# A change to a kernel

A Trainium2 kernel in Tile for eight cores. Each change is traced through the code before it is run; then its result is given, and at the end why.

## The inputs

From the reference program:

~~~python
kernel_name = 'mk_seq_preln_d1_jaxref_r4_b99a35'
_drawn_inputs = setup_float32
def setup_float32(seed: int=0):
    np.random.seed(seed)
    _w = jnp.asarray
    def _L0_attn_setup():
        import jax, jax.numpy as jnp
        import numpy as np
        DIM, H, KV, HD, WIN = (256, 16, 4, 64, 128)
        EPS = 1e-06
        def rmsnorm(x, w, eps=EPS):
            return x * jax.lax.rsqrt(jnp.mean(x * x, axis=-1, keepdims=True) + eps) * w
        key = jax.random.key(0)
        ks = jax.random.split(key, 7)
        B, T = (4, 512)
        s = 0.02
        return {'x': jax.random.normal(ks[0], (B, T, DIM), dtype=jnp.float32), 'wq': jax.random.normal(ks[1], (H * HD, DIM), dtype=jnp.float32) * s, 'wk': jax.random.normal(ks[2], (KV * HD, DIM), dtype=jnp.float32) * s, 'wv': jax.random.normal(ks[3], (KV * HD, DIM), dtype=jnp.float32) * s, 'wo': jax.random.normal(ks[4], (DIM, H * HD), dtype=jnp.float32) * s, 'q_norm_w': jnp.ones((HD,), dtype=jnp.float32), 'k_norm_w': jnp.ones((HD,), dtype=jnp.float32)}
    _L0_attn_in = _L0_attn_setup()
    def _L0_ffn_setup():
        import jax, jax.numpy as jnp
        import numpy as np
        key = jax.random.key(0)
        ks = jax.random.split(key, 5)
        B, S, D_in, D_out, E, R = (4, 256, 256, 256, 8, 16)
        x = jax.random.normal(ks[0], (B, S, D_in), dtype=jnp.float32)
        weight = jax.random.normal(ks[1], (D_out, D_in), dtype=jnp.float32) / np.sqrt(D_in)
        gate_w = jax.random.normal(ks[2], (E, D_in), dtype=jnp.float32) / np.sqrt(D_in)
        lora_U = jax.random.normal(ks[3], (E, R, D_in), dtype=jnp.float32) / np.sqrt(D_in)
        lora_V = jax.random.normal(ks[4], (E, D_out, R), dtype=jnp.float32) / np.sqrt(R)
        return {'x': x, 'weight': weight, 'gate_w': gate_w, 'lora_U': lora_U, 'lora_V': lora_V}
    _L0_ffn_in = _L0_ffn_setup()
    _d = {'L0_attn_x': _L0_attn_in['x'], 'L0_attn_wq': _L0_attn_in['wq'], 'L0_attn_wk': _L0_attn_in['wk'], 'L0_attn_wv': _L0_attn_in['wv'], 'L0_attn_wo': _L0_attn_in['wo'], 'L0_attn_q_norm_w': _L0_attn_in['q_norm_w'], 'L0_attn_k_norm_w': _L0_attn_in['k_norm_w'], 'L0_ffn_weight': _L0_ffn_in['weight'], 'L0_ffn_gate_w': _L0_ffn_in['gate_w'], 'L0_ffn_lora_U': _L0_ffn_in['lora_U'], 'L0_ffn_lora_V': _L0_ffn_in['lora_V']}
    _x0 = _d['L0_attn_x']
    _d['L0_attn_x'] = jax.random.normal(jax.random.fold_in(jax.random.key(0), 1), (32, 512, 256), dtype=_x0.dtype)
    del _x0
    return _d
def setup_float32(seed=0):
    import zlib
    import numpy as np
    out = dict(_drawn_inputs(seed))
    spreads = {'L0_attn_q_norm_w': (1.0, 0.6), 'L0_attn_k_norm_w': (1.0, 0.6)}
    factors = {'L0_ffn_gate_w': 3.823}
    for name, (base, spread) in spreads.items():
        noise = np.random.default_rng([zlib.crc32(name.encode()), seed]).standard_normal(out[name].shape)
        drawn = base * np.exp(spread * noise) if base else spread * noise
        out[name] = jnp.asarray(drawn.astype(out[name].dtype))
    for name, factor in factors.items():
        out[name] = (out[name] * factor).astype(out[name].dtype)
    return out
def setup_inputs():
    return {k: jnp.asarray(v).astype(jnp.bfloat16) for k, v in setup_float32(0).items()}
~~~

## The kernel

This version passes the check below.

~~~python
from concourse import mybir
import concourse.bass as bass
import concourse.tile as tile
from concourse.replica_groups import PhysicalAddress, get_dma_mask_from_physical, logical_to_physical_core_id
BF = mybir.dt.bfloat16
F32 = mybir.dt.float32
ALU = mybir.AluOpType
ACTF = mybir.ActivationFunctionType
AX = mybir.AxisListType
def input_shard_spec():
    return {"L0_attn_x": (("core_a", "core_b", "hbm"), None, None)}
def kernel(tc, ins, outs):
    nc = tc.nc
    out = outs[0]
    x = ins["L0_attn_x"]
    wq, wk, wv, wo = (ins["L0_attn_" + n] for n in ("wq", "wk", "wv", "wo"))
    qw, kw = ins["L0_attn_q_norm_w"], ins["L0_attn_k_norm_w"]
    W, G, U, V = (ins["L0_ffn_" + n] for n in ("weight", "gate_w", "lora_U", "lora_V"))
    B = 4
    from contextlib import ExitStack
    with ExitStack() as ctx:
        const = ctx.enter_context(tc.sbuf_pool(name="const", bufs=1))
        wload = ctx.enter_context(tc.sbuf_pool(name="wload", bufs=1))
        sb = ctx.enter_context(tc.sbuf_pool(name="sb", bufs=2))
        small = ctx.enter_context(tc.sbuf_pool(name="small", bufs=4))
        big = ctx.enter_context(tc.sbuf_pool(name="big", bufs=2))
        dram = ctx.enter_context(tc.tile_pool(name="dram", bufs=2, space=bass.MemoryType.DRAM))
        ps_sc = ctx.enter_context(tc.psum_pool(name="ps_sc", bufs=2))
        ps_pv = ctx.enter_context(tc.psum_pool(name="ps_pv", bufs=1))
        ps_m = ctx.enter_context(tc.psum_pool(name="ps_m", bufs=3))
        nc.scalar.preload_act_table_set("natural_log_exp_and_others")
        xb = [const.tile([128, 4, 256], BF, name=f"x{b}") for b in range(B)]
        def load_x(q, b):
            q.dma_start(out=xb[b][:], in_=x[b].rearrange("(t p) d -> p t d", p=128))
        def load2(q, name, src):
            t = wload.tile([128, 2, src.shape[1]], BF, name=name)
            q.dma_start(out=t[:], in_=src[:, :].rearrange("(c p) k -> p c k", p=128))
            return t
        wq_s = wload.tile([128, 8, 256], BF, name="wq_s")
        wqv = wq[:, :].rearrange("(p s r d) k -> s p d r k", p=2, s=2, r=4, d=64)
        load_x(nc.sync, 0)
        wk_s = load2(nc.scalar, "wk_s", wk)
        for p in range(2):
            for s in range(2):
                (nc.sync if s else nc.scalar).dma_start(
                    out=wq_s[64 * s:64 * s + 64, 4 * p:4 * p + 4], in_=wqv[s, p])
        wv_s = load2(nc.scalar, "wv_s", wv)
        load_x(nc.sync, 1)
        qw_s = const.tile([128, 1], BF, name="qw_s")
        kw_s = const.tile([128, 1], BF, name="kw_s")
        for s in range(2):
            nc.sync.dma_start(out=qw_s[64 * s:64 * s + 64, :], in_=qw[:].unsqueeze(1))
            nc.sync.dma_start(out=kw_s[64 * s:64 * s + 64, :], in_=kw[:].unsqueeze(1))
        for b in (2, 3):
            load_x(nc.sync, b)
        wo_s = load2(nc.sync, "wo_s", wo)
        W_s = load2(nc.sync, "W_s", W)
        U_s = wload.tile([128, 256], BF, name="U_s")
        nc.sync.dma_start(out=U_s[:], in_=U[:, :, :].rearrange("e r d -> (e r) d"))
        G_s = wload.tile([8, 256], BF, name="G_s")
        nc.sync.dma_start(out=G_s[:], in_=G[:, :])
        V_s = wload.tile([128, 2, 8, 16], BF, name="V_s")
        with nc.allow_non_contiguous_dma(reason="small"):
            for c in range(2):
                nc.sync.dma_start(out=V_s[:, c], in_=V[:, c * 128:(c + 1) * 128, :].rearrange("e p r -> p e r"))
        ident = const.tile([128, 128], BF, name="ident")
        nc.gpsimd.memset(ident[:], 1.0)
        nc.gpsimd.affine_select(ident[:], ident[:], pattern=[[1, 128]], compare_op=ALU.is_equal,
                                fill=0.0, base=0, channel_multiplier=-1)
        eps5 = const.tile([128, 1], F32, name="eps5")
        nc.vector.memset(eps5[:], 1e-5)
        eps6 = const.tile([128, 1], F32, name="eps6")
        nc.vector.memset(eps6[:], 1e-6)
        sel = const.tile([128, 3, 32], BF, name="sel")
        nc.vector.memset(sel[:], 0.0)
        for a in range(3):
            for s in range(2):
                nc.vector.memset(sel[64 * s:64 * s + 64, a, 2 * a + s:2 * a + s + 1], 1.0 / 64)
        V1 = const.tile([128, 16, 4, 65], BF, name="V1")
        nc.gpsimd.memset(V1[:, :, :, 64:65], 1.0)
        wqk = const.tile([128, 1], F32, name="wqk")
        nc.vector.tensor_tensor(wqk[:], qw_s[:], kw_s[:], ALU.mult)
        nc.vector.tensor_scalar(wqk[:], wqk[:], 0.125, None, ALU.mult)
        wqT = const.tile([128, 2, 8, 128], BF, name="wqT")
        wkT = const.tile([128, 2, 2, 128], BF, name="wkT")
        wvT = const.tile([128, 2, 256], BF, name="wvT")
        woT = const.tile([128, 8, 256], BF, name="woT")
        fw = const.tile([128, 2, 392], BF, name="fw")
        VT = const.tile([128, 256], BF, name="VT")
        def tposes(blocks, evict):
            ps = ps_m.tile([128, 8, 128], BF, name="pm")
            for j, blk in enumerate(blocks):
                n = blk.shape[0]
                nc.tensor.transpose(ps[:, j, :n], blk, ident[:n, :n])
            evict(ps)
        def prep_k():
            tposes([wk_s[:, c, k * 128:(k + 1) * 128] for k in range(2) for c in range(2)] +
                   [wv_s[:, c, k * 128:(k + 1) * 128] for k in range(2) for c in range(2)],
                   lambda ps: (nc.scalar.copy(wkT[:], ps[:, 0:4].rearrange("p (k c) n -> p k c n", k=2)),
                               nc.vector.tensor_copy(wvT[:].rearrange("p k (c n) -> p k c n", c=2),
                                                     ps[:, 4:8].rearrange("p (k c) n -> p k c n", k=2))))
        def prep_q():
            for k in range(2):
                tposes([wq_s[:, i, k * 128:(k + 1) * 128] for i in range(8)],
                       lambda ps: (nc.scalar.copy if k else nc.vector.tensor_copy)(wqT[:, k], ps[:]))
        def prep_rest():
            for c in range(2):
                tposes([wo_s[:, c, j * 128:(j + 1) * 128] for j in range(8)],
                       lambda ps: nc.vector.tensor_copy(woT[:, :, c * 128:(c + 1) * 128], ps[:]))
            def ev(ps):
                nc.vector.tensor_copy(fw[:, :, 0:256].rearrange("p k (c n) -> p k c n", c=2),
                                      ps[:, 0:4].rearrange("p (k c) n -> p k c n", k=2))
                nc.vector.tensor_copy(fw[:, :, 256:384], ps[:, 4:6])
                nc.vector.tensor_scalar(VT[:].rearrange("p (c n) -> p c n", c=2), ps[:, 6:8], 1.0 / 16, None, ALU.mult)
            tposes([W_s[:, c, k * 128:(k + 1) * 128] for k in range(2) for c in range(2)] +
                   [U_s[:, k * 128:(k + 1) * 128] for k in range(2)] +
                   [V_s[:, c].rearrange("p e r -> p (e r)") for c in range(2)], ev)
            tposes([G_s[:, k * 128:(k + 1) * 128] for k in range(2)],
                   lambda ps: nc.vector.tensor_copy(fw[:, :, 384:392], ps[:, 0:2, 0:8]))
        def rstd_of(dst, src, eps):
            tmp = small.tile(list(dst.shape), F32, name="lntmp")
            nc.scalar.activation(tmp[:], src, ACTF.Ln, bias=eps[:])
            nc.scalar.activation(dst, tmp[:], ACTF.Exp, scale=-0.5)
        qn = {}
        ys = {}
        MUL = ALU.mult
        ALL = [[(8, 2), (0, 4), (4, 4)]]
        HALVES = [[(8, 1), (0, 4)], [(9, 1), (4, 4)]]
        def stage_a(b, sets):
            st = small.tile([128, 4, 6], F32, name="st")
            mv = small.tile([128, 4, 2], F32, name="mv")
            rs = small.tile([128, 4], F32, name="rs")
            xn = sb.tile([128, 4, 256], BF, name="xn")
            for t in range(4):
                nc.vector.bn_stats(st[:, t], xb[b][:, t])
                nc.vector.bn_aggr(mv[:, t], st[:, t])
            rstd_of(rs[:], mv[:, :, 1], eps5)
            yield
            for t in range(4):
                nc.vector.tensor_scalar(xn[:, t], xb[b][:, t], mv[:, t, 0:1], rs[:, t:t + 1], ALU.subtract, MUL)
            yield
            xnT = sb.tile([128, 2, 512], BF, name="xnT")
            tposes([xn[:, t, k * 128:(k + 1) * 128] for k in range(2) for t in range(4)],
                   lambda ps: nc.vector.tensor_copy(xnT[:].rearrange("p k (t n) -> p k t n", t=4),
                                                    ps[:].rearrange("p (k t) n -> p k t n", k=2)))
            yield
            raw = big.tile([128, 10, 512], BF, name="raw")
            sq = big.tile([128, 10, 512], BF, name="sq", bufs=1)
            rep = big.tile([128, 10, 512], BF, name="rep")
            q = big.tile([128, 10, 512], BF, name="qn")
            qn[b] = q
            n = 0
            for runs in sets:
                for f, ln in runs:
                    for i in range(f, f + ln):
                        ps = ps_m.tile([128, 512], F32, name="pm")
                        for k in range(2):
                            w = wqT[:, k, i] if i < 8 else wkT[:, k, i - 8]
                            nc.tensor.matmul(ps[:], lhsT=w, rhs=xnT[:, k], start=k == 0, stop=k == 1)
                        (nc.vector.tensor_copy if b == 0 and n % 3 == 2 else nc.scalar.copy)(raw[:, i], ps[:])
                        (nc.gpsimd if n % 2 else nc.vector).tensor_tensor(sq[:, i], raw[:, i], raw[:, i], MUL)
                        n += 1
                        yield
                ssp = ps_m.tile([128, 512], F32, name="pm")
                for g in range(4):
                    here = [(a, f + g) for a, (f, ln) in enumerate(runs) if g < ln]
                    for a, i in here:
                        nc.tensor.matmul(ssp[32 * g:32 * g + 32], lhsT=sel[:, a], rhs=sq[:, i], start=a == here[0][0],
                                         stop=a == here[-1][0], tile_position=(0, 32 * g))
                lnss = sb.tile([128, 512], F32, name="lnss")
                nc.scalar.activation(lnss[:], ssp[:], ACTF.Ln, bias=eps6[:])
                rq = sb.tile([128, 512], BF, name="rq")
                nc.scalar.activation(rq[:], lnss[:], ACTF.Exp, scale=-0.5)
                rqd = dram.tile([128, 512], BF, name="rqd")
                nc.sync.dma_start(out=rqd[:], in_=rq[:])
                src = rqd[:].rearrange("(g a s) n -> s a g n", g=4, s=2)
                for a, (f, ln) in enumerate(runs):
                    for s in range(2):
                        nc.sync.dma_start(out=rep[64 * s:64 * s + 64, f:f + ln, :],
                                          in_=src[s, a, 0:ln].unsqueeze(0).broadcast_to((64, ln, 512)))
                yield
            for t2 in range(2):
                ps = ps_m.tile([128, 2, 256], F32, name="pm")
                for t in range(2):
                    for k in range(2):
                        nc.tensor.matmul(ps[:, t], lhsT=xnT[:, k, (2 * t2 + t) * 128:(2 * t2 + t + 1) * 128],
                                         rhs=wvT[:, k], start=k == 0, stop=k == 1)
                nc.scalar.copy(V1[:, 4 * b + 2 * t2:4 * b + 2 * t2 + 2, :, 0:64],
                               ps[:].rearrange("p t (h d) -> p t h d", h=4))
                yield
            for i in [8, 0, 1, 2, 3, 9, 4, 5, 6, 7]:
                if i >= 8:
                    nc.vector.scalar_tensor_tensor(q[:, i], raw[:, i], wqk[:], rep[:, i], MUL, MUL)
                else:
                    nc.vector.tensor_tensor(q[:, i], raw[:, i], rep[:, i], MUL)
                if i != 8:
                    yield
        def scores(b, u, p):
            q = qn[b]
            Ps = []
            for kt in ([u - 1] if u else []) + [u]:
                sc = ps_sc.tile([128, 2, 512], F32, name="sc")
                for s in range(2):
                    nc.tensor.matmul(sc[:, s], lhsT=q[64 * s:64 * s + 64, 8 + p, kt * 128:(kt + 1) * 128],
                                     rhs=q[64 * s:64 * s + 64, 4 * p:4 * p + 4, u * 128:(u + 1) * 128],
                                     start=True, stop=True)
                P = sb.tile([128, 8, 128], BF, name="P", bufs=6)
                nc.scalar.activation(P[:].rearrange("p (s h) q -> p s (h q)", s=2), sc[:], ACTF.Exp)
                if kt == u:
                    nc.gpsimd.affine_select(P[:], P[:], pattern=[[0, 8], [1, 128]], compare_op=ALU.is_ge,
                                            fill=0.0, base=0, channel_multiplier=-1)
                else:
                    nc.gpsimd.affine_select(P[:], P[:], pattern=[[0, 8], [-1, 128]], compare_op=ALU.is_gt,
                                            fill=0.0, base=0, channel_multiplier=1)
                Ps.append((kt, P))
            return Ps
        def values(b, u, p, Ps):
            if p == 0:
                ys[b, u] = sb.tile([128, 16, 64], BF, name="y", bufs=6)
            y = ys[b, u]
            for s in range(2):
                pv = ps_pv.tile([128, 4, 128], F32, name="pv")
                for h in range(4):
                    for n, (kt, P) in enumerate(Ps):
                        nc.tensor.matmul(pv[:, h, 0:65], lhsT=P[:, 4 * s + h],
                                         rhs=V1[:, 4 * b + kt, 2 * p + s], start=n == 0, stop=n == len(Ps) - 1)
                rc = small.tile([128, 4, 1], F32, name="rc")
                nc.vector.reciprocal(rc[:], pv[:, :, 64:65])
                nc.vector.tensor_tensor(y[:, 8 * p + 4 * s:8 * p + 4 * s + 4], pv[:, :, 0:64],
                                        rc[:].broadcast_to((128, 4, 64)), MUL)
        def stage_c(b, t0, t1, mine):
            n = t1 - t0
            tl = range(n)
            yT = sb.tile([128, 4, 8, 128], BF, name="yT")
            x2 = sb.tile([128, 4, 256], F32, name="x2")
            st = small.tile([128, 4, 6], F32, name="st2")
            mv = small.tile([128, 4, 2], F32, name="mv2")
            rs = small.tile([128, 4], F32, name="rs2")
            for h in range(0, n, 2):
                hl = range(h, min(h + 2, n))
                for t in hl:
                    yf = ys[b, t0 + t][:].rearrange("p h d -> p (h d)")
                    tposes([yf[:, c * 128:(c + 1) * 128] for c in range(8)],
                           lambda ps: (nc.vector.tensor_copy if t == 3 else nc.scalar.copy)(yT[:, t], ps[:]))
                    yield
                ps = ps_m.tile([128, 2, 256], F32, name="pm")
                for t in hl:
                    for c in range(8):
                        nc.tensor.matmul(ps[:, t - h], lhsT=yT[:, t, c], rhs=woT[:, c], start=c == 0, stop=c == 7)
                nc.vector.tensor_tensor(x2[:, h:hl.stop], ps[:, 0:len(hl)], xb[b][:, t0 + h:t0 + hl.stop], ALU.add)
                for t in hl:
                    nc.vector.bn_stats(st[:, t], x2[:, t])
                    nc.vector.bn_aggr(mv[:, t], st[:, t])
                yield
            rstd_of(rs[:, 0:n], mv[:, 0:n, 1], eps5)
            xn = sb.tile([128, 4, 256], BF, name="xn2")
            for t in tl:
                nc.vector.tensor_scalar(xn[:, t], x2[:, t], mv[:, t, 0:1], rs[:, t:t + 1], ALU.subtract, MUL)
            yield
            xT = sb.tile([128, 2, 4, 128], BF, name="xT2")
            tposes([xn[:, t, k * 128:(k + 1) * 128] for k in range(2) for t in tl],
                   lambda ps: nc.vector.tensor_copy(xT[:, :, 0:n], ps[:, 0:2 * n].rearrange("p (k t) n -> p k t n", k=2)))
            yield
            pg = ps_m.tile([128, 4, 8], F32, name="pm")
            for t in tl:
                for k in range(2):
                    nc.tensor.matmul(pg[:, t], lhsT=xT[:, k, t], rhs=fw[:, k, 384:392], start=k == 0, stop=k == 1)
            mx = small.tile([128, 4, 1], F32, name="mx")
            nc.vector.tensor_reduce(mx[:, 0:n], pg[:, 0:n], AX.X, ALU.max)
            gt = small.tile([128, 4, 8], F32, name="g")
            g = gt[:, 0:n]
            nc.vector.tensor_tensor(g, pg[:, 0:n], mx[:, 0:n].broadcast_to((128, n, 8)), ALU.subtract)
            nc.scalar.activation(g, g, ACTF.Exp)
            sm = small.tile([128, 4, 1], F32, name="sm")
            nc.vector.tensor_reduce(sm[:, 0:n], g, AX.X, ALU.add)
            nc.vector.reciprocal(sm[:, 0:n], sm[:, 0:n])
            nc.vector.tensor_tensor(g, g, sm[:, 0:n].broadcast_to((128, n, 8)), MUL)
            yield
            pt = ps_m.tile([128, 4, 128], F32, name="pm")
            for t in tl:
                for k in range(2):
                    nc.tensor.matmul(pt[:, t], lhsT=xT[:, k, t], rhs=fw[:, k, 256:384], start=k == 0, stop=k == 1)
            tg = sb.tile([128, 4, 128], BF, name="tg")
            nc.vector.tensor_tensor(tg[:, 0:n].rearrange("p t (e r) -> p (t e) r", e=8),
                                    pt[:, 0:n].rearrange("p t (e r) -> p (t e) r", e=8),
                                    g.rearrange("p t e -> p (t e)").unsqueeze(2).broadcast_to((128, 8 * n, 16)), MUL)
            yield
            tgT = sb.tile([128, 4, 128], BF, name="tgT")
            tposes([tg[:, t] for t in tl], lambda p2: nc.vector.tensor_copy(tgT[:, 0:n], p2[:, 0:n]))
            yield
            for h in range(0, n, 2):
                hl = range(h, min(h + 2, n))
                ps = ps_m.tile([128, 2, 256], F32, name="pm")
                for t in hl:
                    for k in range(2):
                        nc.tensor.matmul(ps[:, t - h], lhsT=xT[:, k, t], rhs=fw[:, k, 0:256], start=k == 0, stop=False)
                    nc.tensor.matmul(ps[:, t - h], lhsT=tgT[:, t], rhs=VT[:], start=False, stop=True)
                nc.vector.tensor_tensor(mine[:, t0 + h:t0 + hl.stop], ps[:, 0:len(hl)], x2[:, h:hl.stop], ALU.add)
                yield
        PIECES = [(0, 0, 4), (1, 0, 4), (2, 0, 4), (3, 0, 2), (3, 2, 4)]
        land = [dram.tile([t1 - t0, 8, 128, 256], BF, name=f"land{i}", bufs=1) for i, (b, t0, t1) in enumerate(PIECES)]
        ov = out[:, :, :].rearrange("(r b) (t p) d -> b t r p d", b=4, p=128)
        mines = [sb.tile([128, 4, 256], BF, name=f"mine{b}", bufs=1) for b in range(B)]
        cc = ctx.enter_context(tc.collective(replica_groups=[list(range(8))], shared_outs=[a[:] for a in land],
                                             sems=len(PIECES)))
        def exchange(push, pull):
            for arm in tc.SwitchCoreId([mybir.EngineType.Pool, mybir.EngineType.SP], n=256):
                rank = arm.logical % 8
                p0 = logical_to_physical_core_id(arm.logical - rank, arm.node_id_4)
                for i in push:
                    b, t0, t1 = PIECES[i]
                    if rank:
                        to = PhysicalAddress.from_phys(p0, node_id=arm.node_id_4)
                        cc.remote_dma(land[i][:, rank].rearrange("t p d -> p t d"), mines[b][:, t0:t1],
                                      remote_sem=cc.sems[i], pid=to.pnc, routing_id=to.rid,
                                      dma_engine_mask=get_dma_mask_from_physical(int(arm) % 128, p0))
                    else:
                        cc.wait_entry_barrier(synchronizes=[a[:] for a in land])
                        nc.sync.dma_start(out=ov[b, t0:t1, 0].rearrange("t p d -> p t d"), in_=mines[b][:, t0:t1])
                for i in pull:
                    b, t0, t1 = PIECES[i]
                    if rank == 0:
                        inc = sum(get_dma_mask_from_physical(logical_to_physical_core_id(arm.logical + r, arm.node_id_4), p0)
                                  .bit_count() for r in range(1, 8))
                        cc.wait_inc(cc.sems[i], inc, acquire=[land[i][:]])
                        for t in range(t0, t1):
                            nc.sync.dma_start(out=ov[b, t, 1:8], in_=land[i][t - t0, 1:8])
        def take(g, n):
            for _ in range(n):
                if next(g, g) is g:
                    return
                yield
        def chain(*gs):
            for g in gs:
                yield from g
        def mix(a, na, c):
            for _ in range((na + 1) // 2):
                yield from take(a, 2)
                yield from take(c, 1)
            yield from c
        prep_k()
        a0 = stage_a(0, HALVES)
        for _ in range(3):
            next(a0)
        prep_q()
        for _ in take(a0, 5 + 1 + 5 + 1 + 2 + 4):
            pass
        prep_rest()
        ahead = chain(a0, *(stage_a(b, ALL) for b in range(1, B)))
        pend = None
        for b in range(B):
            if b == 0:
                back = take(ahead, 44)
            elif b < B - 1:
                back = mix(ahead, 24, stage_c(b - 1, 0, 4, mines[b - 1]))
            else:
                back = stage_c(2, 0, 4, mines[2])
            for n in range(8):
                u, p = (n // 2, n % 2) if b else (n % 4, n // 4)
                Ps = scores(b, u, p)
                if pend:
                    values(*pend)
                pend = (b, u, p, Ps)
                if b == B - 1:
                    if n == 4:
                        for _ in back:
                            pass
                        back = stage_c(3, 0, 2, mines[3])
                    if n == 5:
                        exchange([2], [1])
                for _ in range(5 if b < B - 1 else 4):
                    next(back, None)
            if b < B - 1:
                for _ in back:
                    pass
                if b:
                    exchange([b - 1], [b - 2] if b > 1 else [])
        values(*pend)
        for _ in back:
            pass
        exchange([3], [2])
        for _ in stage_c(3, 2, 4, mines[3]):
            pass
        exchange([4], [3, 4])
~~~

## The check

Each version is built for the chip and then run in the instruction-level simulator with its race detector on. The run must end, and the outputs must be finite and agree with the reference within bounds. A version can fail by a data race, a semaphore race, a deadlock, NaN or inf, wrong values, a read of memory that it has not written, or a refusal by the build. The simulator fills memory that was never written with NaN and refuses most reads of bytes that still belong to an earlier tile. Tile gives a tile its slot at its first write; tiles of one tag take their slots in the order in which the code first writes them, while other ready work may be reordered; a deadlock over slots is found when the kernel is built. The race detector takes semaphore waits and drains, with what follows from them, as order. Queue order serves between TensorE's matmuls and transposes, except in the row-tile case below; on another engine it does not order a compute instruction's write after an earlier compute instruction's read, whatever the distance. It also counts as data races, when nothing orders them, two engines on one PSUM bank and 32-partition quadrant, reads included; two matmuls from different row tiles of one tiling mode into one bank and quadrant; and two Pool instructions in which different Q7 cores both read or both write the same 16 partitions, the cores being counted from each operand's start partition. A wait on an engine's compute instruction covers its earlier compute instructions. Most reads of SBUF or PSUM bytes last written under another tensor's name are refused, padding included.

## Change 1, to the kernel above

~~~diff
--- before.py
+++ after.py
@@ -17,7 +17,7 @@
     qw, kw = ins["L0_attn_q_norm_w"], ins["L0_attn_k_norm_w"]
     W, G, U, V = (ins["L0_ffn_" + n] for n in ("weight", "gate_w", "lora_U", "lora_V"))
     B = 4
-    from contextlib import ExitStack
+    from contextlib import ExitStack, nullcontext
     with ExitStack() as ctx:
         const = ctx.enter_context(tc.sbuf_pool(name="const", bufs=1))
         wload = ctx.enter_context(tc.sbuf_pool(name="wload", bufs=1))
@@ -87,6 +87,7 @@
         woT = const.tile([128, 8, 256], BF, name="woT")
         fw = const.tile([128, 2, 392], BF, name="fw")
         VT = const.tile([128, 256], BF, name="VT")
+        marks = []
         def tposes(blocks, evict):
             ps = ps_m.tile([128, 8, 128], BF, name="pm")
             for j, blk in enumerate(blocks):
@@ -102,7 +103,7 @@
         def prep_q():
             for k in range(2):
                 tposes([wq_s[:, i, k * 128:(k + 1) * 128] for i in range(8)],
-                       lambda ps: (nc.scalar.copy if k else nc.vector.tensor_copy)(wqT[:, k], ps[:]))
+                       lambda ps: marks.append((nc.scalar.copy if k else nc.vector.tensor_copy)(wqT[:, k], ps[:])))
         def prep_rest():
             for c in range(2):
                 tposes([wo_s[:, c, j * 128:(j + 1) * 128] for j in range(8)],
@@ -126,14 +127,20 @@
         MUL = ALU.mult
         ALL = [[(8, 2), (0, 4), (4, 4)]]
         HALVES = [[(8, 1), (0, 4)], [(9, 1), (4, 4)]]
+        def scale(q, i, raw, by):
+            if i >= 8:
+                nc.vector.scalar_tensor_tensor(q[:, i], raw[:, i], wqk[:], by, MUL, MUL)
+            else:
+                nc.vector.tensor_tensor(q[:, i], raw[:, i], by, MUL)
         def stage_a(b, sets):
             st = small.tile([128, 4, 6], F32, name="st")
             mv = small.tile([128, 4, 2], F32, name="mv")
             rs = small.tile([128, 4], F32, name="rs")
             xn = sb.tile([128, 4, 256], BF, name="xn")
-            for t in range(4):
-                nc.vector.bn_stats(st[:, t], xb[b][:, t])
-                nc.vector.bn_aggr(mv[:, t], st[:, t])
+            with tc.issue_after(marks[0]) if b == 1 else nullcontext():
+                for t in range(4):
+                    nc.vector.bn_stats(st[:, t], xb[b][:, t])
+                    nc.vector.bn_aggr(mv[:, t], st[:, t])
             rstd_of(rs[:], mv[:, :, 1], eps5)
             yield
             for t in range(4):
@@ -171,6 +178,16 @@
                 nc.scalar.activation(lnss[:], ssp[:], ACTF.Ln, bias=eps6[:])
                 rq = sb.tile([128, 512], BF, name="rq")
                 nc.scalar.activation(rq[:], lnss[:], ACTF.Exp, scale=-0.5)
+                if b == 0 and runs is sets[0]:
+                    for a, (f, ln) in enumerate(runs):
+                        for g in range(ln):
+                            ps = ps_m.tile([128, 512], F32, name="pm")
+                            r = 32 * g + 2 * a
+                            nc.tensor.matmul(ps[:], lhsT=ident[:, r:r + 2].unsqueeze(2).broadcast_to((128, 2, 64)),
+                                             rhs=rq[:], start=True, stop=True)
+                            scale(q, f + g, raw, ps[:])
+                    yield
+                    continue
                 rqd = dram.tile([128, 512], BF, name="rqd")
                 nc.sync.dma_start(out=rqd[:], in_=rq[:])
                 src = rqd[:].rearrange("(g a s) n -> s a g n", g=4, s=2)
@@ -188,11 +205,8 @@
                 nc.scalar.copy(V1[:, 4 * b + 2 * t2:4 * b + 2 * t2 + 2, :, 0:64],
                                ps[:].rearrange("p t (h d) -> p t h d", h=4))
                 yield
-            for i in [8, 0, 1, 2, 3, 9, 4, 5, 6, 7]:
-                if i >= 8:
-                    nc.vector.scalar_tensor_tensor(q[:, i], raw[:, i], wqk[:], rep[:, i], MUL, MUL)
-                else:
-                    nc.vector.tensor_tensor(q[:, i], raw[:, i], rep[:, i], MUL)
+            for i in ([8, 0, 1, 2, 3] if b else []) + [9, 4, 5, 6, 7]:
+                scale(q, i, raw, rep[:, i])
                 if i != 8:
                     yield
         def scores(b, u, p):
@@ -241,7 +255,9 @@
                 for t in hl:
                     yf = ys[b, t0 + t][:].rearrange("p h d -> p (h d)")
                     tposes([yf[:, c * 128:(c + 1) * 128] for c in range(8)],
-                           lambda ps: (nc.vector.tensor_copy if t == 3 else nc.scalar.copy)(yT[:, t], ps[:]))
+                           lambda ps: (nc.scalar.copy(yT[:, t, 0:4], ps[:, 0:4]),
+                                       nc.vector.tensor_copy(yT[:, t, 4:8], ps[:, 4:8])) if n < 4 else
+                           (nc.vector.tensor_copy if t == 3 else nc.scalar.copy)(yT[:, t], ps[:]))
                     yield
                 ps = ps_m.tile([128, 2, 256], F32, name="pm")
                 for t in hl:
@@ -297,7 +313,7 @@
                     nc.tensor.matmul(ps[:, t - h], lhsT=tgT[:, t], rhs=VT[:], start=False, stop=True)
                 nc.vector.tensor_tensor(mine[:, t0 + h:t0 + hl.stop], ps[:, 0:len(hl)], x2[:, h:hl.stop], ALU.add)
                 yield
-        PIECES = [(0, 0, 4), (1, 0, 4), (2, 0, 4), (3, 0, 2), (3, 2, 4)]
+        PIECES = [(0, 0, 4), (1, 0, 4), (2, 0, 4), (3, 0, 2), (3, 2, 3), (3, 3, 4)]
         land = [dram.tile([t1 - t0, 8, 128, 256], BF, name=f"land{i}", bufs=1) for i, (b, t0, t1) in enumerate(PIECES)]
         ov = out[:, :, :].rearrange("(r b) (t p) d -> b t r p d", b=4, p=128)
         mines = [sb.tile([128, 4, 256], BF, name=f"mine{b}", bufs=1) for b in range(B)]
@@ -343,7 +359,7 @@
         for _ in range(3):
             next(a0)
         prep_q()
-        for _ in take(a0, 5 + 1 + 5 + 1 + 2 + 4):
+        for _ in take(a0, 5 + 1 + 5 + 1 + 2):
             pass
         prep_rest()
         ahead = chain(a0, *(stage_a(b, ALL) for b in range(1, B)))
@@ -365,7 +381,7 @@
                     if n == 4:
                         for _ in back:
                             pass
-                        back = stage_c(3, 0, 2, mines[3])
+                        back = chain(stage_c(3, 0, 2, mines[3]), stage_c(3, 2, 3, mines[3]))
                     if n == 5:
                         exchange([2], [1])
                 for _ in range(5 if b < B - 1 else 4):
@@ -376,9 +392,12 @@
                 if b:
                     exchange([b - 1], [b - 2] if b > 1 else [])
         values(*pend)
+        last = stage_c(3, 3, 4, mines[3])
+        for _ in range(2):
+            next(last)
         for _ in back:
+            next(last)
+        exchange([3, 4], [2])
+        for _ in last:
             pass
-        exchange([3], [2])
-        for _ in stage_c(3, 2, 4, mines[3]):
-            pass
-        exchange([4], [3, 4])
+        exchange([5], [3, 4, 5])
~~~

### Trace

1. Hunks in order:
 - Import of `nullcontext`; new list `marks`.
 - `prep_q` records the return values of its two `wqT` evictions.
 - New `scale(q, i, raw, by)`; `stage_a(1)` traces its bn_stats under `tc.issue_after(marks[0])`.
 - For b=0, first half-set: the DRAM trip (`rqd`, `rep`) gives way to five matmuls into tag "pm" and five `scale` calls reading PSUM, then `yield; continue`.
 - The last loop of `stage_a` skips 8, 0..3 for b=0.
 - `stage_c` splits the yT eviction between ScalarE and VectorE when n < 4.
 - PIECES goes from 5 to 6; `land` and `cc.sems` follow by `len(PIECES)`.
 - `take(a0, ...)` loses its 4; the tail of b=3 is regrouped and its exchanges become `[3, 4],[2]` and `[5],[3, 4, 5]`.

2. Is `marks[0]` there when read? `prep_q()` runs before `ahead` is built, and `tposes` calls `evict(ps)` at once, so k is 0 for the first append: `nc.vector.tensor_copy`. `stage_a(1)` begins only inside `ahead`. The edge therefore runs from later VectorE instructions to an earlier VectorE one, with no cycle. The `with` block holds no `yield`, so nothing else is traced inside it. For b=0 the conditional picks `nullcontext()` without evaluating `marks[0]`.

3. Is the broadcast matmul correct? `sel[64s.., a, 2a+s] = 1/64`, and ssp is written at `32*g`, so the mean for (g, a, s) sits on partition 32g+2a+s. The removed source, `"(g a s) n -> s a g n"` with g=4 and s=2, used the same index. New: `r = 32 * g + 2 * a`; column m = 64s+d of `ident[:, r:r+2].unsqueeze(2).broadcast_to((128, 2, 64))` picks row r+s. Runs `[(8, 1), (0, 4)]`: a=0, g=0 gives r=0 for i=8; a=1, g=0..3 gives r=2, 34, 66, 98 for i=0..3. Output partition 64s+d receives rq[r+s], which is what `rep[64s:64s+64]` held. The product with 1.0 keeps the bf16 value.

4. Can the 126 zero-weighted rows bring NaN, since 0 times NaN is NaN? Each of the four g has at least the a=1 matmul, M=32, so all 128 partitions of ssp are written. Unused columns of `sel` are 0.0, giving ssp=0; Ln(1e-6) and then Exp(-0.5·) give about 1000. Finite, so they contribute 0.

5. Operands: lhsT and rhs are bf16 in SBUF, K=128, M=2·64=128, N=512, one fp32 bank. The stationary operand has a later dim of step 0; partitions still come from dim 0, and the element steps are 1 and 0. Whether the builder accepts a three-dim stationary operand is not spelled out by any printed line; multi-dim moving operands already stand in `scores`. In `scale`, only `by` is in PSUM; raw is in SBUF and `wqk` is a pointer scalar. The Trainium skill's PSUM page allows a VectorE instruction one tensor input from PSUM, and q is written to SBUF.

6. Slots of "pm": three banks (ps_sc takes 2×2, ps_pv 1, ps_m 3, in all 8). The five new tiles are first written in code order after ssp; the fourth waits for the reader of the first, `scale` on VectorE. That needs raw and, for i=8, wqk, both traced earlier. Nothing waits on something later. The start=True matmuls each own a whole bank, so no open group is cleared.

7. Does anything still read `rep[:, 8]` or `rep[:, 0:4]` for b=0? The first half now skips their DMA. The loop is `([8, 0, 1, 2, 3] if b else []) + [9, 4, 5, 6, 7]`, so b=0 reads 9 and 4..7 only, and the second set `[(9, 1), (4, 4)]` fills them. b=1..3 use ALL, which fills all ten. `qn[b] = q` precedes the early writes.

8. Yield counts of `stage_a(0)`. Before: 3, 5, 1, 5, 1, 2, 9. Now the last is 5. The code takes 3, then 14 in place of 18: V1 is done, and q 8 and 0..3 were traced at the first set. Left are 5 yields, as before the change. At n=0 of b=0 the five `next(back)` calls run 9, 4, 5, 6, 7; p=1 is first scored at n=4. `take(ahead, 44)` therefore reaches the same place in stages 1 and 2.

9. The eviction split puts ScalarE on `ps[:, 0:4]` and VectorE on `ps[:, 4:8]` of one 2 KiB bank. Could both read at once? The skill states that such reads collide. Here both accesses are to one tile, and Tile's bank tracking serializes a same-bank pair of two engines within a tensor. The lambda parses as tuple-if-else-call, and the two halves cover all eight blocks.

10. Tail of b=3. `stage_c(3,0,2)` has 2+1+1+1+1+1+1+1 = 9 yields; a one-tile call has 8. From n=4, 16 nexts run. Calls 1..9 are the first generator; call 10, at n=6, enters `stage_c(3, 2, 3)`. Is `ys[3, 2]` whole by then? `values(3,2,0)` is traced at n=5 and `values(3,2,1)` at n=6 before the nexts. Yes. Calls 10..16 make its yields 1..7. After the loop `values(*pend)` is (3,3,1), completing `ys[3, 3]`; only then does `next(last)` run twice.

11. `for _ in back` yields once more, with mine[:, 2:3] written, and `next(last)` moves to its third of 8 yields, so no StopIteration escapes. Then `exchange([3, 4], [2])` finds mines[3] columns 0:2 and 2:3 both written. The rest of `last` writes 3:4 before `exchange([5], ...)`.

12. Slots in that interleaving: x2, yT and xn2 have two buffers. (3,3,4) takes those of (3,0,2), whose readers are all traced earlier; (3,2,3) keeps the other. No pm tile is held across a yield. The "y" tag has six slots, and the four of b=2 are drained by n=4.

13. Shapes at n=1: hl=range(0,1); `ps[:, 0:2]` splits as (k=2, t=1); `mx[:, 0:1]` broadcasts to (128,1,8); tg rearranges to (128,8,16). All consistent.

14. Exchange: six lands and six semaphores, one per piece, so no wait can be met by another piece's increments. Pushes cover 0, 1, 2, 3+4, 5; pulls 0, 1, 2, 3+4+5, each once and after its push. `land[4]` is [1,8,128,256], read at t-t0=0. `wait_entry_barrier` is now called twice in one arm; earlier arms that call it do so once. Its body is not printed.

15. Weighing: no fault follows from the printed lines. The riskiest new access is the PSUM-fed `scale` behind the broadcast stationary operand; `r = 32 * g + 2 * a` closes its values, and Tile's dependency on the pm tile closes its order. The remaining doubt is builder acceptance of that operand and the doubled barrier call. The version is expected to pass.

Verdict before the run: it passes the check (chance of passing: 86 in 100).

### Result

The version was refused by the build.

~~~text
AssertionError: matmul: the stationary operand (lhsT) lowers to [[128, 128], [1, 2], [0, 64]], which must be a [K, M] pattern with exactly one free dimension (got 3 dims including the partition dim); slice or rearrange lhsT so its free dims merge (the compiler back end: "RHS AP can only have one free dimension")
~~~

## Trying a fix

The build refuses the `lhsT` of the broadcast matmul for b=0. `ident[:, r:r + 2]` gives the pair [1, 2], and `.unsqueeze(2).broadcast_to((128, 2, 64))` adds [0, 64]. Steps 1 and 0 cannot merge, so there are two free dimensions where one is required; step 5 left this open. A constant tile with each of the two identity columns repeated 64 times supplies a uniform step. The offsets r are 0 for a=0 and 2, 34, 66, 98 for a=1, which a+g numbers 0 to 4. Swapping the operands would transpose the result. A second slip lies behind the refused line: `tc.issue_after(marks[0])` gets the `BassInstruction` that `tensor_copy` returns, an object without a `name`, where the edge needs the instruction inside it, likely `.ins`.

~~~diff
--- before.py
+++ after.py
@@ -68,4 +68,8 @@
         nc.gpsimd.affine_select(ident[:], ident[:], pattern=[[1, 128]], compare_op=ALU.is_equal,
                                 fill=0.0, base=0, channel_multiplier=-1)
+        pick = const.tile([128, 5, 128], BF, name="pick")
+        for j, r in enumerate([0, 2, 34, 66, 98]):
+            nc.gpsimd.tensor_copy(pick[:, j].rearrange("p (s d) -> p s d", s=2),
+                                  ident[:, r:r + 2].unsqueeze(2).broadcast_to((128, 2, 64)))
         eps5 = const.tile([128, 1], F32, name="eps5")
         nc.vector.memset(eps5[:], 1e-5)
@@ -138,5 +142,5 @@
             rs = small.tile([128, 4], F32, name="rs")
             xn = sb.tile([128, 4, 256], BF, name="xn")
-            with tc.issue_after(marks[0]) if b == 1 else nullcontext():
+            with tc.issue_after(marks[0].ins) if b == 1 else nullcontext():
                 for t in range(4):
                     nc.vector.bn_stats(st[:, t], xb[b][:, t])
@@ -183,7 +187,5 @@
                         for g in range(ln):
                             ps = ps_m.tile([128, 512], F32, name="pm")
-                            r = 32 * g + 2 * a
-                            nc.tensor.matmul(ps[:], lhsT=ident[:, r:r + 2].unsqueeze(2).broadcast_to((128, 2, 64)),
-                                             rhs=rq[:], start=True, stop=True)
+                            nc.tensor.matmul(ps[:], lhsT=pick[:, a + g], rhs=rq[:], start=True, stop=True)
                             scale(q, f + g, raw, ps[:])
                     yield
~~~

`pick[:, a + g]` is 128 contiguous columns, one free dimension, with the values of the refused operand. The copies start at partition 0 and Tile orders them after `ident`. The tile adds 1280 bytes per partition to roughly 200,000 claimed, under the usable 208 KiB. The attribute `.ins` rests on no printed line and is the main risk; after it come the regrouped tail and two entry-barrier calls in one arm, which read as sound. Passing is more likely than not. Chance of passing: 82 in 100.

The patched version passed the check.

The run confirms that `pick[:, a + g]` is accepted and that the whole version passes the check; it was not run on a chip. The patch cures the fault for the check, keeps every part of the change, and costs five Pool copies and 1280 bytes per partition. `.ins` was a guess at left-out lines: the run accepts it, but no printed run shows `marks[0]` refused, so that "second slip" is not proven.

## Why change 1 failed

The message itself gives the deciding rule: a stationary operand is a [K, M] pattern with one free dimension. These two free dims would merge only if the outer step equalled inner step times count, and here that is 0 · 64 = 0 against 1. Before the change the 64-fold repeat was made by the DMA that fills `rep`, on its source side, so no matmul operand carried it.

On a chip. The build refuses this version, so no program exists and nothing reaches a chip.

The trace in hindsight. Step 5 went wrong. It saw the operand and wrote "Whether the builder accepts a three-dim stationary operand is not spelled out by any printed line; multi-dim moving operands already stand in `scores`". Those are `rhs` operands and say nothing for `lhsT`. Step 15 then named "builder acceptance of that operand" as a remaining doubt and still forecast a pass.

The printed code held a warning: every matmul `lhsT` of the passing kernel has one free dimension, such as `wqT[:, k, i]`, `sel[:, a]`, `P[:, 4 * s + h]` and `tgT[:, t]`. The blocks given to `tposes` are flattened where needed, as in `V_s[:, c].rearrange("p e r -> p (e r)")`. The step-0 broadcast was the first stationary pattern that could not merge.

Step 3 was right about the values: `pick` in the patched version encodes the same rows. A recount of steps 8, 10 and 11 holds. Step 2 took the return value kept in `marks[0]` for the instruction itself and did not ask what `tc.issue_after` accepts. The patched version hands it `marks[0].ins`, and the runs shown do not settle whether `marks[0]` alone would have been refused next.

To carry over. When a change feeds a matmul a broadcast or rearranged `lhsT`, lower the view to step/count pairs and check that its free dims merge into one. A multi-dim `rhs` elsewhere in the kernel is no evidence for the stationary side.
